# A change to a kernel

A Trainium2 kernel in Tile. Each change is traced through the code before it is run; then its result is given, and at the end why.

## The inputs

From the reference program:

~~~python
kernel_name = 'mk_conv_seq_d1_conv_nchw384_a830e4'
def setup_inputs(seed: int = 0):
    np.random.seed(seed)
    _w = jnp.asarray
    def _rec_inputs():
        import jax
        import jax.numpy as jnp
        _gk = jax.random.key(seed)
        x = -0.0005058 + 1 * jax.random.normal(jax.random.fold_in(_gk, 1), (4, 384, 48, 48), jnp.float32)
        return x
    x = _rec_inputs()
    def _L0_conv_setup():
        import jax, jax.numpy as jnp
        import numpy as np
        from jax import lax
        DIM = 384
        NUM_HEADS = 8
        HEAD_DIM = DIM // NUM_HEADS
        KS = 7
        LN_EPS = 1e-06
        BN_EPS = 1e-05
        def _layernorm(t, g, b):
            mu = jnp.mean(t, axis=-1, keepdims=True)
            var = jnp.mean(jnp.square(t - mu), axis=-1, keepdims=True)
            return (t - mu) * lax.rsqrt(var + LN_EPS) * g + b
        key = jax.random.key(seed)
        ks = jax.random.split(key, 8)
        B, C, H, W = (4, DIM, 48, 48)
        x = jax.random.normal(ks[0], (B, C, H, W), dtype=jnp.float32)
        conv_w = jax.random.normal(ks[1], (C, 1, KS, KS), dtype=jnp.float32) * (1.0 / KS)
        bn_gamma = jnp.ones((C,), jnp.float32)
        bn_beta = jnp.zeros((C,), jnp.float32)
        bn_mean = jnp.zeros((C,), jnp.float32)
        bn_var = jnp.ones((C,), jnp.float32)
        ln_gamma = jnp.ones((C,), jnp.float32)
        ln_beta = jnp.zeros((C,), jnp.float32)
        qkv_w = jax.random.normal(ks[2], (3 * C, C), dtype=jnp.float32) * C ** (-0.5)
        qkv_b = jnp.zeros((3 * C,), jnp.float32)
        proj_w = jax.random.normal(ks[3], (C, C), dtype=jnp.float32) * C ** (-0.5)
        proj_b = jnp.zeros((C,), jnp.float32)
        return dict(x=x, conv_w=conv_w, bn_gamma=bn_gamma, bn_beta=bn_beta, bn_mean=bn_mean, bn_var=bn_var, ln_gamma=ln_gamma, ln_beta=ln_beta, qkv_w=qkv_w, qkv_b=qkv_b, proj_w=proj_w, proj_b=proj_b)
    _L0_conv_all = _L0_conv_setup()
    _L0_conv_in = {k: v for k, v in _L0_conv_all.items() if k in ('conv_w', 'bn_gamma', 'bn_beta', 'bn_mean', 'bn_var', 'ln_gamma', 'ln_beta', 'qkv_w', 'qkv_b', 'proj_w', 'proj_b', )}
    del _L0_conv_all
    return {
        "x": x,
        "L0_conv_conv_w": _L0_conv_in["conv_w"],
        "L0_conv_bn_gamma": _L0_conv_in["bn_gamma"],
        "L0_conv_bn_beta": _L0_conv_in["bn_beta"],
        "L0_conv_bn_mean": _L0_conv_in["bn_mean"],
        "L0_conv_bn_var": _L0_conv_in["bn_var"],
        "L0_conv_ln_gamma": _L0_conv_in["ln_gamma"],
        "L0_conv_ln_beta": _L0_conv_in["ln_beta"],
        "L0_conv_qkv_w": _L0_conv_in["qkv_w"],
        "L0_conv_qkv_b": _L0_conv_in["qkv_b"],
        "L0_conv_proj_w": _L0_conv_in["proj_w"],
        "L0_conv_proj_b": _L0_conv_in["proj_b"],
    }
~~~

## The kernel

This version passes the check below. Parts that the changes do not touch are left out, as marked.

~~~python
from collections import deque
from contextlib import ExitStack
import concourse.bass as bass
import concourse.tile as tile
from concourse import mybir
from concourse.masks import make_identity
from concourse._compat import with_exitstack
F32 = mybir.dt.float32
AF = mybir.ActivationFunctionType
ALU = mybir.AluOpType
AX = mybir.AxisListType
P = 128
NH = 8
HD = 48
KS = 7
LN_EPS = 1e-6
BN_EPS = 1e-5
SAFE = 1e15
RG = 8
BATCH = 6
NSLOT = 12
X_SLOT, OUT_SLOT, LN_SLOT = 3, 5, 9
def segments(a: bass.AP):
    heads = a[0:288].rearrange("(c h d) f -> h d c f", c=3, h=2)
    tails = a[288:384].rearrange("(h c r) f -> h r c f", h=2, c=3)
    return [(0, heads[0]), (48, tails[0]), (64, heads[1]), (112, tails[1])]
@with_exitstack
def unshifted_pass(
    ctx: ExitStack,
    tc: tile.TileContext,
    x: bass.AP,
# ... lines 32 to 35 left out
    qk_b: bass.AP,
    v_b: bass.AP,
    qkv_wT: bass.AP,
    proj_wT: bass.AP,
    proj_b: bass.AP,
    out: bass.AP,
    inside: bass.AP,
):
    nc = tc.nc
    B, C, N = x.shape
    W = 48
    H = N // W
    CC = C // P
    G = RG * W
    NG = N // G
    NB = G // P
    NP = NH // 2
    KB = N // P
    SCALE = float(HD) ** -0.5
    HA = HD + 1
    NT = B * NG
    PAD = KS // 2
    const = ctx.enter_context(tc.tile_pool(name="const", bufs=1))
    big = ctx.enter_context(tc.tile_pool(name="big", bufs=1))
    work = ctx.enter_context(tc.tile_pool(name="work", bufs=2))
    dram = ctx.enter_context(tc.tile_pool(name="dram", bufs=2, space=bass.MemoryType.DRAM))
    ps_r = ctx.enter_context(tc.tile_pool(name="ps_r", bufs=3, space=bass.MemoryType.PSUM))
    ps_o = ctx.enter_context(tc.tile_pool(name="ps_o", bufs=1, space=bass.MemoryType.PSUM))
    ps_m = ctx.enter_context(tc.tile_pool(name="ps_m", bufs=1, space=bass.MemoryType.PSUM))
    def ring():
        return ps_r.tile([P, 2, 512], F32, tag="r", name="r")
    def bank():
        return ps_m.tile([P, 512], F32, tag="m", name="m")
    def over_chunks(a):
        return a.rearrange("p (o g) -> p o g", o=1).to_broadcast([P, CC, G])
    def load_packed(dst, src):
        for p0, piece in segments(src):
            nc.sync.dma_start(out=dst[p0 : p0 + piece.shape[0]], in_=piece)
    xn = {}
    def load_x(b, g):
        t = big.tile([P, CC, G], F32, tag=f"xn{g}", name=f"xn{b}_{g}")
        load_packed(t, x[b, :, g * G : (g + 1) * G])
        xn[b, g] = t
    slabs = {}
    def load_slab(b, g):
        first, end = max(0, g * RG - PAD), min(H, (g + 1) * RG + PAD)
        t = work.tile([P, CC, (RG + 2 * PAD) * W], F32, tag="slab", name=f"slab{b}_{g}")
        load_packed(t[:, :, 0 : (end - first) * W], x[b, :, first * W : end * W])
        slabs[b, g] = (t, first, end)
    nc.scalar.preload_act_table_set("natural_log_exp_and_others")
    load_slab(0, 0)
    T0 = KS * KS
    table = dram.tile([C, T0 + 4], F32, tag="table", name="table", bufs=1)
    table2 = dram.tile([C, 4], F32, tag="table2", name="table2", bufs=1)
    by_part = table.rearrange("(c p) t -> p c t", p=P)
    by_part2 = table2.rearrange("(c p) t -> p c t", p=P)
    by_head2 = table2.rearrange("(h j d) t -> j d h t", j=2, d=HD)
    with nc.allow_non_contiguous_dma(reason="a few vectors, once"):
        nc.scalar.dma_start(out=by_part[:, :, 0:T0], in_=conv_w)
        for i in range(4):
            nc.scalar.dma_start(out=by_part[:, :, T0 + i], in_=bn[:, i])
        for i in range(2):
            nc.gpsimd.dma_start(out=by_part2[:, :, i], in_=ln[:, i])
            for j in range(2):
                nc.gpsimd.dma_start(out=by_head2[j, :, :, 2 + i], in_=qk_b[j, :, i])
    vec = const.tile([P, CC, T0 + 4], F32, tag="vec", name="vec")
    vec2 = const.tile([P, CC, 4], F32, tag="vec2", name="vec2")
    load_packed(vec, table)
    load_packed(vec2, table2)
    for g in range(NG):
        load_x(0, g)
    w_qk = const.tile([P, CC, 2, CC, P], F32, tag="w_qk", name="w_qk")
    w_v = const.tile([P, CC, C], F32, tag="w_v", name="w_v")
    w_o = const.tile([P, CC, C], F32, tag="w_o", name="w_o")
    staged = []
    for c in range(CC):
        st = work.tile([P, 2, C], F32, tag="pt", name="pt", bufs=9)
        for p0, piece in segments(qkv_wT[:, 0 : 2 * C]):
            nc.scalar.dma_start(
                out=st[p0 : p0 + piece.shape[0]].rearrange("p i f -> p (i f)"), in_=piece[:, c, :]
            )
        staged.append(st)
    for dst, src in ((w_v, qkv_wT[:, 2 * C :]), (w_o, proj_wT)):
        for p0, piece in segments(src):
            nc.scalar.dma_start(out=dst[p0 : p0 + piece.shape[0]], in_=piece)
    vb = const.tile([P, C], F32, tag="vb", name="vb")
    pb = const.tile([P, CC], F32, tag="pb", name="pb")
    nc.scalar.dma_start(out=vb, in_=v_b.to_broadcast([P, C]))
    nc.scalar.dma_start(out=pb, in_=proj_b)
    neg_half = const.tile([P, CC], F32, tag="neg_half", name="neg_half")
    nc.gpsimd.memset(neg_half, -0.5)
    mean_w = const.tile([P, P], F32, tag="mean_w", name="mean_w")
    nc.gpsimd.memset(mean_w, 1.0 / C)
    eps = const.tile([P, 1], F32, tag="eps", name="eps")
    nc.gpsimd.memset(eps, LN_EPS)
    inv = const.tile([P, CC], F32, tag="inv", name="inv")
    shift = const.tile([P, CC], F32, tag="shift", name="shift")
    cw = const.tile([P, CC, T0], F32, tag="cw", name="cw")
    gain, beta = vec2[:, :, 0], vec2[:, :, 1]
    nc.gpsimd.tensor_scalar_add(inv, vec[:, :, T0 + 3], BN_EPS)
    nc.gpsimd.tensor_tensor(inv, inv, neg_half, ALU.pow)
    nc.vector.tensor_mul(inv, inv, vec[:, :, T0])
    nc.vector.tensor_mul(shift, vec[:, :, T0 + 2], inv)
    nc.vector.tensor_sub(shift, vec[:, :, T0 + 1], shift)
    for c in range(CC):
        nc.vector.tensor_scalar(cw[:, c, :], vec[:, c, 0:T0], inv[:, c : c + 1], None, ALU.mult)
    taps = sorted(range(KS * KS), key=lambda t: t != KS * KS // 2)
    accs = {}
    def conv_ops(t):
        b, g = divmod(t, NG)
        if t + 1 < NT:
            load_slab(*divmod(t + 1, NG))
        slab, first, end = slabs.pop((b, g))
        acc = work.tile([P, CC, G], F32, tag="acc", name=f"acc{t}")
        accs[t] = acc
        for c in range(CC):
            img = slab[:, c, : (end - first) * W].rearrange("p (h w) -> p h w", w=W)
            a = acc[:, c, :].rearrange("p (h w) -> p h w", w=W)
            for tap in taps:
                dy, dx = tap // KS - PAD, tap % KS - PAD
                r0, r1 = max(g * RG, -dy), min((g + 1) * RG, H - dy)
                c0, c1 = max(0, -dx), min(W, W - dx)
                if r0 >= r1:
                    continue
                src = img[:, r0 + dy - first : r1 + dy - first, c0 + dx : c1 + dx]
                dst = a[:, r0 - g * RG : r1 - g * RG, c0:c1]
                weight = cw[:, c, tap : tap + 1]
                if tap == taps[0]:
                    nc.vector.tensor_scalar(
                        dst, src, weight, shift[:, c : c + 1], ALU.mult, ALU.add
                    )
                else:
                    nc.vector.scalar_tensor_tensor(dst, src, weight, dst, ALU.mult, ALU.add)
                yield
    points = []
    for t in range(NT):
        if t % NG == 0 and t:
            points += [("kv", t, g) for g in range(NG)]
        points += [("slot", t, s) for s in range(NSLOT)]
    share = {pt: [] for pt in points}
    at = 0
    for t in range(1, NT):
        due = points.index(("slot", t - 1, LN_SLOT))
        n = CC * KS * KS
        for i in range(n):
            share[points[at + i * (due - at) // n]].append(t)
        at = due
    streams = {}
    def convolve(point, half):
        mine = share[point]
        cut = (len(mine) + 1) // 2
        for t in mine[:cut] if half == 0 else mine[cut:]:
            if t not in streams:
                streams[t] = conv_ops(t)
            next(streams[t], None)
    def chunk_sum(src):
        s = work.tile([P, G], F32, tag="sum", name="sum")
        nc.vector.tensor_add(s, src[:, 0, :], src[:, 1, :])
        nc.vector.tensor_add(s, s, src[:, 2, :])
        return s
    def spread_mean(s):
        m = bank()
        nc.tensor.matmul(m[:, :G], lhsT=mean_w, rhs=s, start=True, stop=True)
        return m
    def centre(src, m):
        nc.vector.tensor_sub(src, src, over_chunks(m[:, :G]))
        sq = work.tile([P, CC, G], F32, tag="sq", name="sq", bufs=1)
        nc.scalar.activation(sq, src, AF.Square)
        return sq
    def inverse_root(m):
        y = work.tile([P, G], F32, tag="y", name="y", bufs=1)
        u = work.tile([P, G], F32, tag="u", name="u", bufs=1)
        nc.scalar.activation(u, m[:, :G], AF.Ln, bias=eps)
        nc.scalar.activation(y, u, AF.Exp, scale=-0.5)
        nc.scalar.activation(u, y, AF.Square)
        return y, u
    def newton(m, y, u):
        nc.vector.scalar_tensor_tensor(u, m[:, :G], eps, u, ALU.add, ALU.mult)
        nc.vector.scalar_tensor_tensor(u, u, -1.0, y, ALU.add, ALU.mult)
        nc.vector.scalar_tensor_tensor(y, u, -0.5, y, ALU.mult, ALU.add)
        return y
    def project(dst, weights, src, n=G):
        for c in range(CC):
            nc.tensor.matmul(dst, lhsT=weights(c), rhs=src(c), start=c == 0, stop=c == CC - 1)
    def gather_tails(dst, src):
        for c in range(CC):
            for r in (0, 64):
                nc.sync.dma_start(
                    out=dst[r + 16 * c : r + 16 * c + 16], in_=src[r + HD : r + 64, c, :]
                )
    keys, values = {}, {}
    def keys_values(b, g):
        src = xn[b, g]
        k = big.tile([P, CC, G], F32, tag=f"k{g}", name=f"k{b}_{g}")
        k3 = big.tile([P, G], F32, tag=f"kt{g}", name=f"kt{b}_{g}")
        v = big.tile([P, NB, NH, HA], F32, tag=f"v{g}", name=f"v{b}_{g}")
        nc.gpsimd.memset(v[:, :, :, HD:HA], 1.0)
        for u0 in range(0, CC + NB, 2):
            r = ring()
            for j in range(2):
                u = u0 + j
                if u < CC:
                    project(r[:, j, :G], lambda c: w_qk[:, c, 1, u, :], lambda c: src[:, c, :])
                else:
                    blk = u - CC
                    project(
                        r[:, j, :C],
                        lambda c: src[:, c, blk * P : (blk + 1) * P],
                        lambda c: w_v[:, c, :],
                    )
            for j in range(2):
                u = u0 + j
                if u < CC:
                    nc.scalar.activation(
                        k[:, u, :], r[:, j, :G], AF.Identity, bias=qkb[:, 1, u : u + 1]
                    )
                else:
                    nc.vector.tensor_add(
                        v[:, u - CC, :, 0:HD],
                        r[:, j, :C].rearrange("p (h d) -> p h d", d=HD),
                        vb.rearrange("p (h d) -> p h d", d=HD),
                    )
        gather_tails(k3, k)
        keys[b, g], values[b, g] = (k, k3), v
    qkb = const.tile([P, 2, CC], F32, tag="qkb", name="qkb")
    for c in range(CC):
        st = staged[c]
        heads = st[:, :, 0:288].rearrange("p i (c h d) -> p i c h d", h=2, d=HD)
        tails = st[:, :, 288:384].rearrange("p i (h c r) -> p i h c r", h=2, r=16)
        for h in range(2):
            nc.scalar.copy(w_qk[:, c, :, :, 64 * h : 64 * h + HD], heads[:, :, :, h, :])
            nc.scalar.copy(w_qk[:, c, :, :, 64 * h + HD : 64 * h + 64], tails[:, :, h, :, :])
    for i in range(2):
        m = bank()
        for u in range(CC):
            project(m[:, u : u + 1], lambda c: w_qk[:, c, i, u, :], lambda c: beta[:, c : c + 1])
        nc.vector.tensor_add(qkb[:, i, :], m[:, 0:CC], vec2[:, :, 2 + i])
    nc.vector.tensor_add(qkb[:, 0, :], qkb[:, 0, :], beta)
    m = bank()
    project(m[:, :C], lambda c: beta[:, c : c + 1].to_broadcast([P, P]), lambda c: w_v[:, c, :])
    nc.vector.tensor_add(vb, vb, m[:, :C])
    for c in range(CC):
        nc.scalar.mul(w_qk[:, c], w_qk[:, c], gain[:, c : c + 1])
        nc.scalar.mul(w_v[:, c], w_v[:, c], gain[:, c : c + 1])
    queries = {}
    def query_step(t, u):
        b, g = divmod(t, NG)
        if u == 0:
            q = work.tile([P, CC, G], F32, tag="q", name=f"q{t}")
            q3 = work.tile([P, G], F32, tag="qt", name=f"qt{t}")
            queries[t] = q, q3
        q = queries[t][0]
        m = bank()
        project(m[:, :G], lambda c: w_qk[:, c, 0, u, :], lambda c: xn[b, g][:, c, :])
        nc.scalar.activation(q[:, u, :], m[:, :G], AF.Identity, bias=qkb[:, 0, u : u + 1])
    def query_end(t, rs):
        acc = accs.pop(t)
        q, q3 = queries[t]
        nc.vector.tensor_mul(acc, acc, over_chunks(rs))
        for c in range(CC):
            nc.vector.scalar_tensor_tensor(
                q[:, c, :], acc[:, c, :], gain[:, c : c + 1], q[:, c, :], ALU.mult, ALU.add
            )
        gather_tails(q3, q)
    sums = ps_o.tile([P, 512], F32, tag="o", name="o")
    outputs = {}
    def pair_end(t, p):
        if p == 0:
            ao = work.tile([P, CC, G], F32, tag="ao", name=f"ao{t}")
            ao3 = work.tile([P, G], F32, tag="aot", name=f"aot{t}", bufs=1)
            den = dram.tile([NH, G], F32, tag="den", name=f"den{t}")
            outputs[t] = ao, ao3, den
        ao, ao3, den = outputs[t]
        dst = ao[:, p, :] if p < CC else ao3
        for j in range(2):
            r = 64 * j
            nc.scalar.copy(dst[r : r + HA], sums[r : r + HA, :G])
            nc.sync.dma_start(out=den[2 * p + j : 2 * p + j + 1], in_=dst[r + HD : r + HA])
        if p == NP - 1:
            for c in range(CC):
                for r in (0, 64):
                    nc.sync.dma_start(
                        out=ao[r + HD : r + 64, c, :], in_=ao3[r + 16 * c : r + 16 * c + 16]
                    )
    def divide(t):
        ao, ao3, den = outputs[t]
        few = NH * G // P
        rd = work.tile([P, few], F32, tag="rd", name="rd")
        rden = dram.tile([NH, G], F32, tag="rden", name=f"rden{t}")
        rb = work.tile([P, CC, G], F32, tag="rb", name="rb", bufs=1)
        flat = "h (k f) -> (h k) f"
        nc.sync.dma_start(out=rd, in_=den.rearrange(flat, f=few))
        nc.vector.reciprocal(rd, rd)
        nc.sync.dma_start(out=rden.rearrange(flat, f=few), in_=rd)
        for bound, op in ((SAFE, ALU.is_le), (1 / SAFE, ALU.is_ge)):
            nc.vector.scalar_tensor_tensor(inside, rd, bound, inside, op, ALU.mult)
        heads = rden[0:6].rearrange("(c h) n -> h c n", h=2)
        for j in range(2):
            r = 64 * j
            nc.sync.dma_start(
                out=rb[r : r + HD], in_=heads[j : j + 1].to_broadcast([HD, CC, G])
            )
            last = rden[6 + j : 7 + j].rearrange("o (x n) -> o x n", x=1)
            nc.sync.dma_start(out=rb[r + HD : r + 64], in_=last.to_broadcast([16, CC, G]))
        return rb
    residuals = {}
    def load_residual(t):
        b, g = divmod(t, NG)
        xr = work.tile([P, CC, G], F32, tag="xr", name=f"xr{t}", bufs=1)
        nc.sync.dma_start(
            out=xr, in_=x[b, :, g * G : (g + 1) * G].rearrange("(c p) n -> p c n", p=P)
        )
        residuals[t] = xr
    def output_step(t, co):
        b, g = divmod(t, NG)
        ao, xr = outputs[t][0], residuals[t]
        m = bank()
        project(m[:, :G], lambda c: w_o[:, c, co * P : (co + 1) * P], lambda c: ao[:, c, :])
        nc.vector.scalar_tensor_tensor(
            xr[:, co, :], m[:, :G], pb[:, co : co + 1], xr[:, co, :], ALU.add, ALU.add
        )
        nc.sync.dma_start(
            out=out[b, co * P : (co + 1) * P, g * G : (g + 1) * G], in_=xr[:, co, :]
        )
    weighing = []
    def scores(t, s):
        b = t // NG
        p, k0 = s // (KB // BATCH), s % (KB // BATCH) * BATCH
        q, q3 = queries[t]
        batch = []
        for kb in range(k0, k0 + BATCH):
            k, k3 = keys[b, kb // NB]
            blk = kb % NB
            r = ring()
            for j in range(2):
                rows = slice(64 * j, 64 * j + HD)
                kk, qq = (k[rows, p, :], q[rows, p, :]) if p < CC else (k3[rows], q3[rows])
                nc.tensor.matmul(
                    r[:, j, :G], lhsT=kk[:, blk * P : (blk + 1) * P], rhs=qq, start=True, stop=True
                )
            pt = work.tile([P, 2, G], F32, tag="pt", name="pt", bufs=9)
            nc.scalar.activation(pt, r[:, :, :G], AF.Exp, scale=SCALE)
            batch.append((kb, pt))
        weighing.append((t, p, batch))
    def weigh():
        t, p, batch = weighing.pop(0)
        for kb, pt in batch:
            for j in range(2):
                r = 64 * j
                nc.tensor.matmul(
                    sums[r : r + HA, :G],
                    lhsT=values[t // NG, kb // NB][:, kb % NB, 2 * p + j, :],
                    rhs=pt[:, j, :],
                    start=kb == 0,
                    stop=kb == KB - 1,
                )
        if batch[-1][0] == KB - 1:
            pair_end(t, p)
    first = conv_ops(0)
    for g in range(NG):
        src = xn[0, g]
        for _ in range(12):
            next(first, None)
        m = spread_mean(chunk_sum(src))
        sq = centre(src, m)
        for _ in range(12):
            next(first, None)
        m = spread_mean(chunk_sum(sq))
        rs = newton(m, *inverse_root(m))
        nc.vector.tensor_mul(src, src, over_chunks(rs))
        keys_values(0, g)
        if g == 0:
            for u in range(CC):
                query_step(0, u)
    for _ in first:
        pass
    m = spread_mean(chunk_sum(accs[0]))
    sq = centre(accs[0], m)
    m = spread_mean(chunk_sum(sq))
    query_end(0, newton(m, *inverse_root(m)))
    for t in range(NT):
        b, g = divmod(t, NG)
        if g == 0 and b:
            weigh()
            for gk in range(NG):
                convolve(("kv", t, gk), 0)
                keys_values(b, gk)
                convolve(("kv", t, gk), 1)
        following = t + 1 < NT
        coming = b + 1 < B
        held = {}
        for s in range(NSLOT):
            point = ("slot", t, s)
            scores(t, s)
            convolve(point, 0)
            if s == 0:
                if t:
                    load_residual(t - 1)
                if coming:
                    load_x(b + 1, g)
            if s < CC and following:
                query_step(t + 1, s)
            if s == X_SLOT and coming:
                held["m"] = spread_mean(held.pop("s"))
                held["sq"] = centre(xn[b + 1, g], held.pop("m"))
            if s == X_SLOT + 1 and coming:
                m = spread_mean(held.pop("s"))
                held["root"] = m, *inverse_root(m)
            if s in range(OUT_SLOT, OUT_SLOT + CC) and t:
                output_step(t - 1, s - OUT_SLOT)
            if s == LN_SLOT and following:
                held["m"] = spread_mean(held.pop("s"))
                held["sq"] = centre(accs[t + 1], held.pop("m"))
            if s == LN_SLOT + 1 and following:
                m = spread_mean(held.pop("s"))
                held["root"] = m, *inverse_root(m)
            if weighing[0][0] != t or s:
                weigh()
            convolve(point, 1)
            if s == 0 and t:
                held["rb"] = divide(t - 1)
            if s == X_SLOT - 1 and coming:
                held["s"] = chunk_sum(xn[b + 1, g])
            if s in (X_SLOT, LN_SLOT) and "sq" in held:
                held["s"] = chunk_sum(held.pop("sq"))
            if s == X_SLOT + 1 and coming:
                rs = newton(*held.pop("root"))
                nc.vector.tensor_mul(xn[b + 1, g], xn[b + 1, g], over_chunks(rs))
            if s == OUT_SLOT - 1 and t:
                ao = outputs[t - 1][0]
                nc.vector.tensor_mul(ao, ao, held.pop("rb"))
            if s == LN_SLOT - 1 and following:
                held["s"] = chunk_sum(accs[t + 1])
            if s == LN_SLOT + 1 and following:
                query_end(t + 1, newton(*held.pop("root")))
    weigh()
    load_residual(NT - 1)
    rb = divide(NT - 1)
    ao = outputs[NT - 1][0]
    nc.vector.tensor_mul(ao, ao, rb)
    for co in range(CC):
        output_step(NT - 1, co)
def conv_attention(tc: tile.TileContext, *args):
    nc = tc.nc
    few = NH * RG * 48 // P
    with tc.tile_pool(name="keep", bufs=1) as keep:
        inside = keep.tile([P, few], F32, tag="inside", name="inside")
        outside = keep.tile([P, few], F32, tag="outside", name="outside")
        ones = keep.tile([P, 1], F32, tag="ones_col", name="ones_col")
        total = keep.tile([1, 1], F32, tag="total", name="total")
        flag = keep.tile([1, 1], mybir.dt.int32, tag="flag", name="flag")
        nc.vector.memset(inside, 1.0)
        nc.vector.memset(ones, 1.0)
        unshifted_pass(tc, *args, inside)
        nc.vector.tensor_scalar(outside, inside, 0.5, None, ALU.is_lt)
        with tc.tile_pool(name="ps_f", bufs=1, space=bass.MemoryType.PSUM) as ps_f:
            count = ps_f.tile([1, few], F32, tag="count", name="count")
            nc.tensor.matmul(count, lhsT=ones, rhs=outside, start=True, stop=True)
            nc.vector.tensor_reduce(total, count, AX.X, ALU.add)
        nc.vector.tensor_copy(flag, total)
        n_outside = nc.values_load(flag[0:1, 0:1])
        with tc.If(n_outside > 0):
            shifted_pass(tc, *args)
@with_exitstack
def shifted_pass(
    ctx: ExitStack,
    tc: tile.TileContext,
    x: bass.AP,
# ... lines 504 to 513 left out
):
    nc = tc.nc
    B, C, N = x.shape
    W = 48
    H = N // W
    CC = C // P
    G = RG * W
    NG = N // G
    NB = G // P
    NP = NH // 2
    KB = N // P
    SCALE = float(HD) ** -0.5
    HA = HD + 1
    KP = 64 + HA
    const = ctx.enter_context(tc.tile_pool(name="const", bufs=1))
    work = ctx.enter_context(tc.tile_pool(name="work", bufs=2))
    kv = ctx.enter_context(tc.tile_pool(name="kv", bufs=NG + 1))
    ps_s = ctx.enter_context(tc.tile_pool(name="ps_s", bufs=2, space=bass.MemoryType.PSUM))
    ps_o = ctx.enter_context(tc.tile_pool(name="ps_o", bufs=1, space=bass.MemoryType.PSUM))
    ps_m = ctx.enter_context(tc.tile_pool(name="ps_m", bufs=3, space=bass.MemoryType.PSUM))
    def psum():
        return ps_m.tile([P, 512], F32, tag="m", name="pm")
    x_tiles = {}
    def load_x(b):
        t = const.tile([P, CC, N], F32, tag="x", name=f"x{b}")
        for c in range(CC):
            nc.sync.dma_start(out=t[:, c, :], in_=x[b, c * P : (c + 1) * P, :])
        x_tiles[b] = t
    load_x(0)
    ident = const.tile([P, P], F32, tag="ident", name="ident")
    make_identity(nc, ident)
    neg_half = const.tile([P, NB], F32, tag="neg_half", name="neg_half")
    nc.gpsimd.memset(neg_half, -0.5)
    def load(name, src, shape):
        t = const.tile(shape, F32, tag=name, name=name)
        nc.scalar.dma_start(out=t, in_=src)
        return t
    cw = load("cw", conv_w, [P, CC, KS * KS])
    bn_sb = load("bn_sb", bn, [P, 4, CC])
    ln_sb = load("ln_sb", ln, [P, 2, CC])
    pb = load("pb", proj_b, [P, CC])
    vb = load("vb", v_b.to_broadcast([P, C]), [P, C])
    ln_p = const.tile([P, 2, NP], F32, tag="ln_p", name="ln_p")
    qkb = const.tile([P, 2, NP], F32, tag="qkb", name="qkb")
    nc.gpsimd.memset(ln_p, 0.0)
    nc.gpsimd.memset(qkb, 0.0)
    ones = const.tile([1, NP], F32, tag="ones", name="ones")
# ... lines 561 to 567 left out
    w_qk = const.tile([P, CC, 2, NH, 64], F32, tag="w_qk", name="w_qk")
    w_v = const.tile([P, CC, C], F32, tag="w_v", name="w_v")
    w_o = const.tile([P, CC, C], F32, tag="w_o", name="w_o")
# ... lines 571 to 580 left out
    inv = const.tile([P, CC], F32, tag="inv", name="inv")
    shift = const.tile([P, CC], F32, tag="shift", name="shift")
# ... lines 583 to 589 left out
    def normalized(src, dst):
        xt = work.tile([P, NB, C], F32, tag="xt", name="xt")
        st = work.tile([P, NB, nc.vector.BN_STATS_DIM], F32, tag="st", name="st")
        mv = work.tile([P, NB, nc.vector.BN_AGGR_DIM], F32, tag="mv", name="mv")
        rs = work.tile([P, NB], F32, tag="rs", name="rs")
# ... lines 595 to 618 left out
    def x_normalized(b, g):
        xs = x_tiles[b]
        kept = {}
        def dst(xt, blk):
            kept["xn"] = xt
            return xt[:, blk, :].rearrange("p (h d) -> p h d", d=HD)
# ... lines 625 to 627 left out
        xnT = work.tile([P, CC, G], F32, tag="xnT", name="xnT")
# ... lines 629 to 642 left out
        return xnT
    def pair_projection(xnT, which, p, dst):
        ps = psum()
        for c in range(CC):
            nc.tensor.matmul(
                ps[:, :G],
                lhsT=w_qk[:, c, which, 2 * p : 2 * p + 2, :].rearrange("p h d -> p (h d)"),
                rhs=xnT[:, c, :],
                start=c == 0,
                stop=c == CC - 1,
            )
        nc.scalar.activation(dst, ps[:, :G], AF.Identity, bias=qkb[:, which, p : p + 1])
    keys, values = {}, {}
    def kv_part(b, g):
        xnT = yield from x_normalized(b, g)
        k = kv.tile([P, NP, G], F32, tag="k", name=f"k{b}_{g}")
        v = kv.tile([P, NB, NH, HA], F32, tag="v", name=f"v{b}_{g}")
# ... lines 660 to 679 left out
        keys[b, g], values[b, g] = k, v
    taps = sorted(range(KS * KS), key=lambda t: t != KS * KS // 2)
    queries, residuals = {}, {}
    def q_part(b, g):
        xs = x_tiles[b]
        xr = work.tile([P, CC, G], F32, tag="xr", name=f"xr{b}_{g}")
        nc.gpsimd.tensor_copy(xr, xs[:, :, g * G : (g + 1) * G])
        residuals[b, g] = xr
        acc = work.tile([P, CC, G], F32, tag="acc", name="acc", bufs=1)
# ... lines 689 to 708 left out
        lt = work.tile([P, NB, NH, 64], F32, tag="lt", name="lt", bufs=1)
# ... lines 710 to 716 left out
        for p in range(NP):
            q = work.tile([P, G], F32, tag="q", name=f"q{b}_{g}_{p}", bufs=2 * NP)
# ... lines 719 to 733 left out
    def max_part(b, g, p):
        q = queries[b, g][p]
        part = work.tile([P, 2 * NB, NG], F32, tag="part", name="part")
# ... lines 737 to 751 left out
        neg = work.tile([P, 2 * NB], F32, tag="neg", name="neg")
# ... lines 753 to 755 left out
        negT = work.tile([2 * NB, P], F32, tag="negT", name="negT")
# ... lines 757 to 765 left out
    def pair_output(b, g, p, osb):
        if p == 0:
            outputs[b, g] = work.tile([P, NB, NH, HD], F32, tag="ao", name="ao", bufs=1)
        ao = outputs[b, g]
# ... lines 770 to 777 left out
        rden = work.tile([P, NB, 2, 1], F32, tag="rden", name="rden")
# ... lines 779 to 785 left out
    def group_output(b, g):
        ao = outputs.pop((b, g))
        xr = residuals.pop((b, g))
        aoT = work.tile([P, CC, G], F32, tag="aoT", name="aoT", bufs=1)
# ... lines 790 to 799 left out
        for co in range(CC):
# ... lines 801 to 817 left out
    def advance(n):
        for _ in range(n):
            while behind:
                try:
                    next(behind[0])
                    break
                except StopIteration:
                    behind.popleft()
            else:
                return
    def finish():
        while behind:
            advance(1)
    def attention(b, g, p, ahead, units):
        q = queries[b, g][p]
        o = ps_o.tile([P, 512], F32, tag="o", name="o")
        osb = work.tile([P, G], F32, tag="osb", name="osb")
        nc.gpsimd.memset(osb[32:64, :], 0.0)
        def weigh(kb, pt):
            for j in range(2):
                r = 64 * j
                nc.tensor.matmul(
                    o[r : r + HA, :G],
                    lhsT=values[b, kb // NB][:, kb % NB, 2 * p + j, :],
                    rhs=pt[:, j, :],
                    start=kb == 0,
                    stop=kb == KB - 1,
                )
        last = None
        for kb in range(KB):
            s = ps_s.tile([P, 2, 512], F32, tag="s", name="s")
# ... lines 849 to 858 left out
            pt = work.tile([P, 2, G], F32, tag="pt", name="pt", bufs=3)
# ... lines 860 to 880 left out
        for _ in max_part(b, 0, 0):
# ... lines 882 to 904 left out
def kernel(**inputs):
# ... lines 906 to 909 left out
    B, C, H, W = x.shape
    def given(name):
        return np.asarray(inputs["L0_conv_" + name])
    def by_channel(*names):
        return np.stack([given(n) for n in names]).reshape(len(names), -1, P).transpose(2, 0, 1)
    def by_pair(v):
        return v.reshape(-1, NH // 2, 2, HD).transpose(2, 3, 0, 1)
# ... lines 917 to 932 left out
    for name, a in laid.items():
        a = np.ascontiguousarray(a)
        arrays[f"in_{name}_dram"] = a
        args.append(
            nc.dram_tensor(
# ... lines 938 to 940 left out
    args.append(nc.dram_tensor("out_0_dram", (B, C, H * W), F32, kind="ExternalOutput").ap())
# ... lines 942 to 946 left out
~~~

## The check

Each version is built for the chip and then run in the instruction-level simulator with its race detector on. The run must end, and the outputs must be finite and agree with the reference within bounds. A version can fail by a data race, a semaphore race, a deadlock, NaN or inf, wrong values, a read of memory that it has not written, or a refusal by the build. The simulator fills memory that was never written with NaN and refuses most reads of bytes that still belong to an earlier tile. Tile gives a tile its slot at its first write; tiles of one tag take their slots in the order in which the code first writes them, while other ready work may be reordered; a deadlock over slots is found when the kernel is built.

## Change 1, to the kernel above

~~~diff
--- before.py
+++ after.py
@@ -1,5 +1,6 @@
 from collections import deque
 from contextlib import ExitStack
+from itertools import chain
 import concourse.bass as bass
 import concourse.tile as tile
 from concourse import mybir
@@ -19,7 +20,8 @@
 RG = 8
 BATCH = 6
 NSLOT = 12
-X_SLOT, OUT_SLOT, LN_SLOT = 3, 5, 9
+X_SLOTS = 4, 7
+OUT_SLOTS = 5, 8, 10
 def segments(a: bass.AP):
     heads = a[0:288].rearrange("(c h d) f -> h d c f", c=3, h=2)
     tails = a[288:384].rearrange("(h c r) f -> h r c f", h=2, c=3)
@@ -62,15 +64,17 @@
     ps_r = ctx.enter_context(tc.tile_pool(name="ps_r", bufs=3, space=bass.MemoryType.PSUM))
     ps_o = ctx.enter_context(tc.tile_pool(name="ps_o", bufs=1, space=bass.MemoryType.PSUM))
     ps_m = ctx.enter_context(tc.tile_pool(name="ps_m", bufs=1, space=bass.MemoryType.PSUM))
+    engines = {mybir.EngineType.PE, mybir.EngineType.DVE, mybir.EngineType.Activation}
+    ctx.enter_context(tc.manual_schedule(engines=engines))
     def ring():
         return ps_r.tile([P, 2, 512], F32, tag="r", name="r")
     def bank():
         return ps_m.tile([P, 512], F32, tag="m", name="m")
     def over_chunks(a):
         return a.rearrange("p (o g) -> p o g", o=1).to_broadcast([P, CC, G])
-    def load_packed(dst, src):
+    def load_packed(dst, src, queue=nc.sync):
         for p0, piece in segments(src):
-            nc.sync.dma_start(out=dst[p0 : p0 + piece.shape[0]], in_=piece)
+            queue.dma_start(out=dst[p0 : p0 + piece.shape[0]], in_=piece)
     xn = {}
     def load_x(b, g):
         t = big.tile([P, CC, G], F32, tag=f"xn{g}", name=f"xn{b}_{g}")
@@ -84,6 +88,8 @@
         slabs[b, g] = (t, first, end)
     nc.scalar.preload_act_table_set("natural_log_exp_and_others")
     load_slab(0, 0)
+    for g in range(NG):
+        load_x(0, g)
     T0 = KS * KS
     table = dram.tile([C, T0 + 4], F32, tag="table", name="table", bufs=1)
     table2 = dram.tile([C, 4], F32, tag="table2", name="table2", bufs=1)
@@ -100,10 +106,8 @@
                 nc.gpsimd.dma_start(out=by_head2[j, :, :, 2 + i], in_=qk_b[j, :, i])
     vec = const.tile([P, CC, T0 + 4], F32, tag="vec", name="vec")
     vec2 = const.tile([P, CC, 4], F32, tag="vec2", name="vec2")
-    load_packed(vec, table)
-    load_packed(vec2, table2)
-    for g in range(NG):
-        load_x(0, g)
+    load_packed(vec, table, nc.scalar)
+    load_packed(vec2, table2, nc.scalar)
     w_qk = const.tile([P, CC, 2, CC, P], F32, tag="w_qk", name="w_qk")
     w_v = const.tile([P, CC, C], F32, tag="w_v", name="w_v")
     w_o = const.tile([P, CC, C], F32, tag="w_o", name="w_o")
@@ -111,17 +115,17 @@
     for c in range(CC):
         st = work.tile([P, 2, C], F32, tag="pt", name="pt", bufs=9)
         for p0, piece in segments(qkv_wT[:, 0 : 2 * C]):
-            nc.scalar.dma_start(
+            nc.gpsimd.dma_start(
                 out=st[p0 : p0 + piece.shape[0]].rearrange("p i f -> p (i f)"), in_=piece[:, c, :]
             )
         staged.append(st)
-    for dst, src in ((w_v, qkv_wT[:, 2 * C :]), (w_o, proj_wT)):
-        for p0, piece in segments(src):
-            nc.scalar.dma_start(out=dst[p0 : p0 + piece.shape[0]], in_=piece)
+    load_packed(w_v, qkv_wT[:, 2 * C :], nc.gpsimd)
+    load_packed(w_o, proj_wT, nc.gpsimd)
     vb = const.tile([P, C], F32, tag="vb", name="vb")
+    vbp = const.tile([P, CC, 1], F32, tag="vbp", name="vbp")
     pb = const.tile([P, CC], F32, tag="pb", name="pb")
-    nc.scalar.dma_start(out=vb, in_=v_b.to_broadcast([P, C]))
-    nc.scalar.dma_start(out=pb, in_=proj_b)
+    nc.gpsimd.dma_start(out=vb, in_=v_b.to_broadcast([P, C]))
+    nc.gpsimd.dma_start(out=pb, in_=proj_b)
     neg_half = const.tile([P, CC], F32, tag="neg_half", name="neg_half")
     nc.gpsimd.memset(neg_half, -0.5)
     mean_w = const.tile([P, P], F32, tag="mean_w", name="mean_w")
@@ -132,13 +136,14 @@
     shift = const.tile([P, CC], F32, tag="shift", name="shift")
     cw = const.tile([P, CC, T0], F32, tag="cw", name="cw")
     gain, beta = vec2[:, :, 0], vec2[:, :, 1]
-    nc.gpsimd.tensor_scalar_add(inv, vec[:, :, T0 + 3], BN_EPS)
-    nc.gpsimd.tensor_tensor(inv, inv, neg_half, ALU.pow)
-    nc.vector.tensor_mul(inv, inv, vec[:, :, T0])
-    nc.vector.tensor_mul(shift, vec[:, :, T0 + 2], inv)
-    nc.vector.tensor_sub(shift, vec[:, :, T0 + 1], shift)
-    for c in range(CC):
-        nc.vector.tensor_scalar(cw[:, c, :], vec[:, c, 0:T0], inv[:, c : c + 1], None, ALU.mult)
+    def taps_weights():
+        nc.gpsimd.tensor_scalar_add(inv, vec[:, :, T0 + 3], BN_EPS)
+        nc.gpsimd.tensor_tensor(inv, inv, neg_half, ALU.pow)
+        nc.vector.tensor_mul(inv, inv, vec[:, :, T0])
+        nc.vector.tensor_mul(shift, vec[:, :, T0 + 2], inv)
+        nc.vector.tensor_sub(shift, vec[:, :, T0 + 1], shift)
+        for c in range(CC):
+            nc.vector.tensor_scalar(cw[:, c, :], vec[:, c, 0:T0], inv[:, c : c + 1], None, ALU.mult)
     taps = sorted(range(KS * KS), key=lambda t: t != KS * KS // 2)
     accs = {}
     def conv_ops(t):
@@ -167,24 +172,46 @@
                 else:
                     nc.vector.scalar_tensor_tensor(dst, src, weight, dst, ALU.mult, ALU.add)
                 yield
-    points = []
+    def spare(t, s, half):
+        b, g = divmod(t, NG)
+        other = 0.0
+        if b + 1 < B:
+            other += {(3, 1): 1.0, (4, 1): 1.4, (5, 1): 1.0, (8, 0): 3.0}.get((s, half), 0.0)
+        if t:
+            other += {(2, 0): 0.7, (4, 1): 1.4}.get((s, half), 0.0)
+            other += 0.6 if half and s in OUT_SLOTS else 0.0
+        if t + 1 < NT:
+            first, second = norm_slots(t)
+            other += {
+                (first - 1, 1): 1.0,
+                (first, 1): 1.4,
+                (first + 1, 1): 1.0,
+                (second + 1, 0): 4.7,
+            }.get((s, half), 0.0)
+        return max(0.0, 4.0 - other)
+    def norm_slots(t):
+        return (6, 9) if t else (8, 10)
+    points, room = [], []
     for t in range(NT):
         if t % NG == 0 and t:
-            points += [("kv", t, g) for g in range(NG)]
-        points += [("slot", t, s) for s in range(NSLOT)]
+            points += [("kv", t, g, h) for g in range(NG) for h in range(2)]
+            room += [4.0] * (2 * NG)
+        points += [("slot", t, s, h) for s in range(NSLOT) for h in range(2)]
+        room += [spare(t, s, h) for s in range(NSLOT) for h in range(2)]
     share = {pt: [] for pt in points}
     at = 0
     for t in range(1, NT):
-        due = points.index(("slot", t - 1, LN_SLOT))
-        n = CC * KS * KS
-        for i in range(n):
-            share[points[at + i * (due - at) // n]].append(t)
+        due = points.index(("slot", t - 1, norm_slots(t - 1)[0], 0))
+        total, n, done, sofar = sum(room[at:due]), CC * KS * KS, 0, 0.0
+        for i in range(at, due):
+            sofar += room[i]
+            upto = round(n * sofar / total)
+            share[points[i]] += [t] * (upto - done)
+            done = upto
         at = due
     streams = {}
-    def convolve(point, half):
-        mine = share[point]
-        cut = (len(mine) + 1) // 2
-        for t in mine[:cut] if half == 0 else mine[cut:]:
+    def convolve(*point):
+        for t in share[point]:
             if t not in streams:
                 streams[t] = conv_ops(t)
             next(streams[t], None)
@@ -199,6 +226,7 @@
         return m
     def centre(src, m):
         nc.vector.tensor_sub(src, src, over_chunks(m[:, :G]))
+    def squares(src):
         sq = work.tile([P, CC, G], F32, tag="sq", name="sq", bufs=1)
         nc.scalar.activation(sq, src, AF.Square)
         return sq
@@ -208,7 +236,7 @@
         nc.scalar.activation(u, m[:, :G], AF.Ln, bias=eps)
         nc.scalar.activation(y, u, AF.Exp, scale=-0.5)
         nc.scalar.activation(u, y, AF.Square)
-        return y, u
+        return m, y, u
     def newton(m, y, u):
         nc.vector.scalar_tensor_tensor(u, m[:, :G], eps, u, ALU.add, ALU.mult)
         nc.vector.scalar_tensor_tensor(u, u, -1.0, y, ALU.add, ALU.mult)
@@ -229,6 +257,7 @@
         k = big.tile([P, CC, G], F32, tag=f"k{g}", name=f"k{b}_{g}")
         k3 = big.tile([P, G], F32, tag=f"kt{g}", name=f"kt{b}_{g}")
         v = big.tile([P, NB, NH, HA], F32, tag=f"v{g}", name=f"v{b}_{g}")
+        keys[b, g], values[b, g] = (k, k3), v
         nc.gpsimd.memset(v[:, :, :, HD:HA], 1.0)
         for u0 in range(0, CC + NB, 2):
             r = ring()
@@ -250,33 +279,53 @@
                         k[:, u, :], r[:, j, :G], AF.Identity, bias=qkb[:, 1, u : u + 1]
                     )
                 else:
-                    nc.vector.tensor_add(
-                        v[:, u - CC, :, 0:HD],
-                        r[:, j, :C].rearrange("p (h d) -> p h d", d=HD),
-                        vb.rearrange("p (h d) -> p h d", d=HD),
+                    nc.scalar.copy(
+                        v[:, u - CC, :, 0:HD], r[:, j, :C].rearrange("p (h d) -> p h d", d=HD)
                     )
-        gather_tails(k3, k)
-        keys[b, g], values[b, g] = (k, k3), v
+            if u0 == 2:
+                gather_tails(k3, k)
+            yield
     qkb = const.tile([P, 2, CC], F32, tag="qkb", name="qkb")
-    for c in range(CC):
-        st = staged[c]
-        heads = st[:, :, 0:288].rearrange("p i (c h d) -> p i c h d", h=2, d=HD)
-        tails = st[:, :, 288:384].rearrange("p i (h c r) -> p i h c r", h=2, r=16)
-        for h in range(2):
-            nc.scalar.copy(w_qk[:, c, :, :, 64 * h : 64 * h + HD], heads[:, :, :, h, :])
-            nc.scalar.copy(w_qk[:, c, :, :, 64 * h + HD : 64 * h + 64], tails[:, :, h, :, :])
-    for i in range(2):
+    def weights_layout():
+        for c in range(CC):
+            st = staged[c]
+            heads = st[:, :, 0:288].rearrange("p i (c h d) -> p i c h d", h=2, d=HD)
+            tails = st[:, :, 288:384].rearrange("p i (h c r) -> p i h c r", h=2, r=16)
+            for h in range(2):
+                nc.scalar.copy(w_qk[:, c, :, :, 64 * h : 64 * h + HD], heads[:, :, :, h, :])
+                nc.scalar.copy(w_qk[:, c, :, :, 64 * h + HD : 64 * h + 64], tails[:, :, h, :, :])
+        r = ring()
+        for i in range(2):
+            for u in range(CC):
+                project(
+                    r[:, 0, 8 * i + u : 8 * i + u + 1],
+                    lambda c: w_qk[:, c, i, u, :],
+                    lambda c: beta[:, c : c + 1],
+                )
+        project(
+            r[:, 1, :C], lambda c: beta[:, c : c + 1].to_broadcast([P, P]), lambda c: w_v[:, c, :]
+        )
+        for c in range(CC):
+            nc.scalar.mul(w_qk[:, c], w_qk[:, c], gain[:, c : c + 1])
+        for c in range(CC):
+            nc.scalar.mul(w_v[:, c], w_v[:, c], gain[:, c : c + 1])
+        for i in range(2):
+            nc.vector.tensor_add(qkb[:, i, :], r[:, 0, 8 * i : 8 * i + CC], vec2[:, :, 2 + i])
+        nc.vector.tensor_add(qkb[:, 0, :], qkb[:, 0, :], beta)
+        nc.vector.tensor_add(vb, vb, r[:, 1, :C])
+        row = dram.tile([1, C], F32, tag="row", name="row", bufs=1)
+        nc.sync.dma_start(out=row, in_=vb[0:1, :])
+        with nc.allow_non_contiguous_dma(reason="one vector, once"):
+            load_packed(vbp, row.rearrange("o c -> c o"))
+    def output_bias():
         m = bank()
-        for u in range(CC):
-            project(m[:, u : u + 1], lambda c: w_qk[:, c, i, u, :], lambda c: beta[:, c : c + 1])
-        nc.vector.tensor_add(qkb[:, i, :], m[:, 0:CC], vec2[:, :, 2 + i])
-    nc.vector.tensor_add(qkb[:, 0, :], qkb[:, 0, :], beta)
-    m = bank()
-    project(m[:, :C], lambda c: beta[:, c : c + 1].to_broadcast([P, P]), lambda c: w_v[:, c, :])
-    nc.vector.tensor_add(vb, vb, m[:, :C])
-    for c in range(CC):
-        nc.scalar.mul(w_qk[:, c], w_qk[:, c], gain[:, c : c + 1])
-        nc.scalar.mul(w_v[:, c], w_v[:, c], gain[:, c : c + 1])
+        for co in range(CC):
+            project(
+                m[:, co : co + 1],
+                lambda c: w_o[:, c, co * P : (co + 1) * P],
+                lambda c: vbp[:, c, :],
+            )
+        nc.vector.tensor_add(pb, pb, m[:, 0:CC])
     queries = {}
     def query_step(t, u):
         b, g = divmod(t, NG)
@@ -391,83 +440,100 @@
                 )
         if batch[-1][0] == KB - 1:
             pair_end(t, p)
-    first = conv_ops(0)
-    for g in range(NG):
-        src = xn[0, g]
-        for _ in range(12):
-            next(first, None)
-        m = spread_mean(chunk_sum(src))
-        sq = centre(src, m)
-        for _ in range(12):
-            next(first, None)
-        m = spread_mean(chunk_sum(sq))
-        rs = newton(m, *inverse_root(m))
-        nc.vector.tensor_mul(src, src, over_chunks(rs))
-        keys_values(0, g)
-        if g == 0:
+    streams[1] = conv_ops(1)
+    early = chain(conv_ops(0), streams[1])
+    def convolve_first(n):
+        for _ in range(n):
+            next(early, None)
+    making = iter(())
+    for g in range(NG + 1):
+        src = xn[0, g] if g < NG else accs[0]
+        if g == NG:
             for u in range(CC):
                 query_step(0, u)
-    for _ in first:
-        pass
-    m = spread_mean(chunk_sum(accs[0]))
-    sq = centre(accs[0], m)
-    m = spread_mean(chunk_sum(sq))
-    query_end(0, newton(m, *inverse_root(m)))
+        m = spread_mean(chunk_sum(src))
+        next(making, None)
+        centre(src, m)
+        sq = squares(src)
+        if g == 0:
+            taps_weights()
+        convolve_first(8)
+        m = spread_mean(chunk_sum(sq))
+        next(making, None)
+        root = inverse_root(m)
+        convolve_first(8)
+        rs = newton(*root)
+        if g == NG:
+            query_end(0, rs)
+            break
+        nc.vector.tensor_mul(src, src, over_chunks(rs))
+        convolve_first(14)
+        next(making, None)
+        if g == 0:
+            weights_layout()
+        making = keys_values(0, g)
+    output_bias()
     for t in range(NT):
         b, g = divmod(t, NG)
         if g == 0 and b:
             weigh()
             for gk in range(NG):
-                convolve(("kv", t, gk), 0)
-                keys_values(b, gk)
-                convolve(("kv", t, gk), 1)
+                making = keys_values(b, gk)
+                next(making)
+                convolve("kv", t, gk, 0)
+                next(making)
+                convolve("kv", t, gk, 1)
+                next(making)
         following = t + 1 < NT
-        coming = b + 1 < B
-        held = {}
+        coming = None
+        total = {}
+        first, second = norm_slots(t)
         for s in range(NSLOT):
-            point = ("slot", t, s)
             scores(t, s)
-            convolve(point, 0)
+            if s == 2 and t:
+                rb = divide(t - 1)
+            if s == X_SLOTS[1] + 1 and coming is not None:
+                rs = newton(*root)
+                nc.vector.tensor_mul(coming, coming, over_chunks(rs))
+            if s == second + 1 and following:
+                query_end(t + 1, newton(*root))
+            if s == X_SLOTS[0] + 1 and coming is not None:
+                sq = squares(coming)
+            if s == first + 1 and following:
+                sq = squares(accs[t + 1])
+            convolve("slot", t, s, 0)
             if s == 0:
                 if t:
                     load_residual(t - 1)
-                if coming:
+                if b + 1 < B:
                     load_x(b + 1, g)
+                    coming = xn[b + 1, g]
             if s < CC and following:
                 query_step(t + 1, s)
-            if s == X_SLOT and coming:
-                held["m"] = spread_mean(held.pop("s"))
-                held["sq"] = centre(xn[b + 1, g], held.pop("m"))
-            if s == X_SLOT + 1 and coming:
-                m = spread_mean(held.pop("s"))
-                held["root"] = m, *inverse_root(m)
-            if s in range(OUT_SLOT, OUT_SLOT + CC) and t:
-                output_step(t - 1, s - OUT_SLOT)
-            if s == LN_SLOT and following:
-                held["m"] = spread_mean(held.pop("s"))
-                held["sq"] = centre(accs[t + 1], held.pop("m"))
-            if s == LN_SLOT + 1 and following:
-                m = spread_mean(held.pop("s"))
-                held["root"] = m, *inverse_root(m)
+            if s in total:
+                m = spread_mean(total.pop(s))
+            elif s in OUT_SLOTS and t:
+                output_step(t - 1, OUT_SLOTS.index(s))
             if weighing[0][0] != t or s:
                 weigh()
-            convolve(point, 1)
-            if s == 0 and t:
-                held["rb"] = divide(t - 1)
-            if s == X_SLOT - 1 and coming:
-                held["s"] = chunk_sum(xn[b + 1, g])
-            if s in (X_SLOT, LN_SLOT) and "sq" in held:
-                held["s"] = chunk_sum(held.pop("sq"))
-            if s == X_SLOT + 1 and coming:
-                rs = newton(*held.pop("root"))
-                nc.vector.tensor_mul(xn[b + 1, g], xn[b + 1, g], over_chunks(rs))
-            if s == OUT_SLOT - 1 and t:
+            if s == X_SLOTS[0] and coming is not None:
+                centre(coming, m)
+            if s == first and following:
+                centre(accs[t + 1], m)
+            if (s == X_SLOTS[1] and coming is not None) or (s == second and following):
+                root = inverse_root(m)
+            convolve("slot", t, s, 1)
+            if s == OUT_SLOTS[0] - 1 and t:
                 ao = outputs[t - 1][0]
-                nc.vector.tensor_mul(ao, ao, held.pop("rb"))
-            if s == LN_SLOT - 1 and following:
-                held["s"] = chunk_sum(accs[t + 1])
-            if s == LN_SLOT + 1 and following:
-                query_end(t + 1, newton(*held.pop("root")))
+                nc.vector.tensor_mul(ao, ao, rb)
+            if s == X_SLOTS[0] - 1 and coming is not None:
+                total[X_SLOTS[0]] = chunk_sum(coming)
+            if s == first - 1 and following:
+                total[first] = chunk_sum(accs[t + 1])
+            if s == X_SLOTS[0] + 1 and coming is not None:
+                total[X_SLOTS[1]] = chunk_sum(sq)
+            if s == first + 1 and following:
+                total[second] = chunk_sum(sq)
     weigh()
     load_residual(NT - 1)
     rb = divide(NT - 1)
~~~

### Trace

1. The diff, hunk by hunk.
- Imports and constants: `chain`, `X_SLOTS = 4, 7` and `OUT_SLOTS = 5, 8, 10` arrive.
- `manual_schedule` covers PE, DVE and Activation, so their written order matters. `load_packed` gains a queue argument.
- The `xn` loads move earlier, and `vec`/`vec2` move to the scalar queue. The staged, `w_v`, `w_o`, `vb` and `pb` loads move to gpsimd. `vbp` is `[P, CC, 1]`.
- `taps_weights` wraps the cw/inv/shift code.
- `spare`, `norm_slots`, `room` and `share` spread the convolution by weight, and `convolve` takes the half in its key.
- `centre` loses its square and `squares` gains it. `inverse_root` returns `m` too.
- `keys_values` becomes a generator, uses `scalar.copy` for v, and registers its tiles first.
- `weights_layout` uses one ring tile and the DRAM tile `row`. `output_bias` uses one bank.
- The prologue loop runs `NG + 1` trips. The main loop's slots are re-placed.

2. Sizes: N = 2304, G = 384, NG = 6, NB = 3, CC = 3, KB = 18 and NT = 24. PSUM stays at 3*2 + 1 + 1 = 8 banks. SBUF growth is only the small `vbp`.

3. Are the tap weights ready before the first convolution? `taps_weights()` is called at g = 0, before the first `convolve_first(8)`, so `cw` and `shift` have writers first. One stream is 3*49 = 147 steps. Trips 0 to 5 take 30 steps each, 180 in all, so `accs[0]` is complete when trip 6 reads it. The other 33 steps, and 16 more in trip 6, belong to conv 1. Its later `next(streams[t], None)` calls tolerate early exhaustion. Closed.

4. Bias algebra. v loses its bias, and softmax weights sum to one after `divide`, so the value bias passes unchanged to `w_o`. `output_bias` adds that product to `pb`. `vbp` is written by `load_packed(vbp, row.rearrange("o c -> c o"))`, with pieces such as [48, 3, 1] in the same packing as `w_o`. The beta product reads `w_v` before the `scalar.mul` by gain. The columns `8 * i + u` of `r[:, 0]` are separate, completed groups. As the Trainium skill's PSUM page states, a `first_mm` clears written bits and not data, so finished columns keep their values. Closed.

5. Does the written order deadlock over `pt` (9 buffers)? In slot s the six tiles of batch s-1 are still held, which leaves three for batch s. Score matmuls 1 to 3 take the three ring tiles. Exps 1 to 3 take the three free pt tiles and release the rings to matmuls 4 to 6. Exp 4 waits for `weigh()` of batch s-1. PE reaches that after matmul 6 and any bank matmul. The bank matmul of a slot needs only work from earlier slots: `query_step` at slots 1 and 2 waits for the ACT read of slot s-1, and `spread_mean` for sums made on DVE earlier. The count fits exactly, with no cycle.

6. The one `m` bank. For t >= 1 the X root is made at slot 7 and `newton` frees it at slot 8, ahead of `output_step` 1. The norm root is made at 9 and freed at 10, ahead of `output_step` 2. For t = 0 the slots are 4, 7, 8 and 10, with no output steps. `total` keys never coincide. `rb` is made at slot 2 and used at slot 4. `sq` of x is made at 5 and summed there, and `sq` of acc is made at 7 (9 for t = 0). The last interval of `share` ends before `("slot", t, first, 0)`, while `chunk_sum(accs[t + 1])` stands after half 1 of first-1. Closed.

7. How often is each generator advanced? `for u0 in range(0, CC + NB, 2)` gives u0 = 0, 2, 4, with one `yield` after each. Three `next` calls are needed to emit all three parts.
- u0 = 0 writes k chunks 0 and 1.
- u0 = 2 writes k chunk 2 and v block 0, then gathers tails.
- u0 = 4 writes v blocks 1 and 2.
In batches b >= 1 there are three `next(making)` per gk. That path is complete.

8. The prologue, run by hand. At g = 0 `making` is empty and all three `next(making, None)` do nothing; it then becomes `keys_values(0, 0)`. Trip 1 has calls after the first `spread_mean`, after the second, and after `convolve_first(14)`. Tile (0, 0) is complete. Trip 3 does the same for (0, 2), and trip 5 for (0, 4). Trip 5 ends with `making = keys_values(0, 5)`.

9. Trip 6, g = NG. The first `next` emits u0 = 0 and the second emits u0 = 2. Then `rs = newton(*root)`, and under `if g == NG:` come `query_end(0, rs)` and `break`. The third `next(making, None)` stands below that `break` and is not reached.

10. Does anything advance it later? After the loop comes `output_bias()`. For t = 0, `if g == 0 and b:` is false because b = 0. At t = 6 `making` is rebound to `keys_values(1, 0)`. The u0 = 4 part of `keys_values(0, 5)` is therefore never emitted.

11. Who writes and who reads those bytes? `v0_5` gets column 48 of each head from `memset(v[:, :, :, HD:HA], 1.0)`, and block 0 from u = 3. Blocks 1 and 2, columns 0:48, have no writer. `values[0, 5]` is already registered at the generator's start, so no lookup error stops the build. In `weigh()` for t = 0, kb = 16 and 17 give `values[0, 5][:, 1, ...]` and `[:, 2, ...]`, 49 columns per head, as `lhsT`. Tag `v5` lives in `big` with `bufs=1`, and this is its first tile, so no earlier batch's values lie there. The read is of never-written memory, filled with NaN, and it would carry NaN into `sums`.

12. Remaining places. The k side of (0, 5) is whole: chunk 2 and `gather_tails` belong to u0 = 2, so the scores for kb = 15 to 17 are sound. `load_x(b + 1, g)` at slot 0 follows the last reader, `query_step(t, u)`, of the previous trip. The omitted fallback lines are not needed for the verdict.

13. Ranking. The missing third advance is certain on every schedule and is met at pair 0 of t = 0, in the second half of its keys. NaN in the output would be its consequence; the fault itself is the read of v blocks 1 and 2 that nothing wrote. The tight pt/ring count closes and is expected not to hang. The forecast is a failure by a never-written read, with NaN as the nearest alternative label.

Verdict before the run: it reads memory that it has not written, or goes out of bounds (chance of passing: 3 in 100).

### Result

The version read memory that it had not written, or went out of bounds.

~~~text
RuntimeError: Attempt to read data for sbuf tensor v0_5_779 (id: 90) accessed memory that's partially uninitialized
~~~

## Trying a fix

Steps 9 to 11 already found this: `v0_5_779` in the message is the tile `v0_5` of `keys_values(0, 5)`, partially uninitialized because its third part is never emitted. A repair must advance `making` once more before the `break` that leaves trip 6, ahead of `weigh()`.

~~~diff
--- before.py
+++ after.py
@@ -465,4 +465,5 @@
         rs = newton(*root)
         if g == NG:
+            next(making, None)
             query_end(0, rs)
             break
~~~

The third advance emits the projections and copies for v blocks 1 and 2 of `v0_5`, so every column that `weigh()` reads has a writer. It takes one more ring tile, whose earlier users all have their reads written before it, so no slot cycle should arise. The remaining risk is a fault hidden behind the stopped run, in the slot order of the main loop or in the bias moved into `pb`; neither shows one by reading. Chance of passing: 88 in 100.

The patched version passed the check.

The pass confirms that the third advance in trip 6 closes the unwritten read, with the `pt`, ring and bank order holding under it; the patched version was not run on a chip. It is a cure: the missing matmuls and copies now enter the program, and no part of the change is given up. The same advance could stand after `query_end(0, rs)` or just before `output_bias()`. It need not come before the `break`, as the try said it must, but it must be ahead of the `weigh()` that reads the tile.

## Why change 1 failed

A generator runs only as far as it is advanced, so work behind a `yield` that is never passed does not enter the program. That comes from the code; the check adds its refusal of unwritten bytes. Before the change `keys_values(0, g)` was a plain call and finished on the spot. A chip would be harmed too: batch 0 would weigh whatever SBUF held (not run).

The trace in hindsight. The forecast was right, by the true cause. Steps 7 to 11 decided it, and their counts hold, as do the 30 steps per trip, 180 in all against 147, and the 8 banks. One sentence of step 5 is too strong: "The bank matmul of a slot needs only work from earlier slots". Where a root is pending at slot 8 or 10 of t >= 1, `output_step` takes the `m` bank only after the `newton` written earlier in the same slot has read it, as step 6 itself says. At slot 8 of t = 0 `spread_mean` waits in the same way for the `newton` of x in that slot. Each such `newton` is DVE work that waits for a root made in the slot before, not for this slot's exps, so no cycle follows. Step 12 names the wrong last reader at t = 6 and 12: there `keys_values(b, 0)`, written at the head of the same trip, reads `xn[b, 0]` after `query_step` has. It too is written before the load of slot 0, so the order that step 12 claims holds. The failing run stopped in the simulator, so its build had found no deadlock over slots, which supports the closures of the `pt`, ring and bank questions in steps 5 and 6; the pass of the patched version supports them too. The deciding steps did not rest on left-out lines.

To carry over. When a function becomes a generator advanced by hand inside a loop, count for each object made, the last one above all, the advances on every path up to the first reader, the path that leaves by `break` included. They must reach every part of the work that is read; code after the last `yield` needs one advance more than there are yields.
